# A change to a kernel

A Trainium2 kernel in Tile for eight cores. Each change is traced through the code before it is run; then its result is given, and at the end why.

## The inputs

From the reference program:

~~~python
kernel_name = 'mk_perceiver_d1_seqx_r4_b5f8c8'
~~~

The reference program's inputs, by name, type and shape, before any split over the cores:

~~~text
x: bfloat16 [64, 32, 256]
ctx_768: bfloat16 [64, 257, 192]
L0_xattn_Wq: bfloat16 [256, 256]
L0_xattn_bq: bfloat16 [256]
L0_xattn_Wk: bfloat16 [192, 256]
L0_xattn_bk: bfloat16 [256]
L0_xattn_Wv: bfloat16 [192, 256]
L0_xattn_bv: bfloat16 [256]
L0_xattn_Wo: bfloat16 [256, 256]
L0_xattn_bo: bfloat16 [256]
L0_attn_W: bfloat16 [256, 256]
L0_attn_proj: bfloat16 [256]
L0_attn_concat_w: bfloat16 [256, 512]
L0_attn_concat_b: bfloat16 [256]
L0_ffn_Wg: bfloat16 [8, 256]
L0_ffn_W1: bfloat16 [8, 1024, 256]
L0_ffn_b1: bfloat16 [8, 1024]
L0_ffn_Wo: bfloat16 [256, 512]
L0_ffn_bo: bfloat16 [256]
~~~

## The kernel

This version passes the check below.

~~~python
import ml_dtypes
import numpy as np
import concourse.bass as bass
import concourse.tile as tile
from concourse import mybir
F32 = mybir.dt.float32
BF = mybir.dt.bfloat16
U32 = mybir.dt.uint32
I32 = mybir.dt.int32
AF = mybir.ActivationFunctionType
OP = mybir.AluOpType
EN = mybir.EngineType
GROUPS = [list(range(8))]
NEG = -1e30
def input_shard_spec():
    ax = ("core_a", "core_b", "hbm")
    return {
        "x": (ax, None, None),
        "ctx_768": (ax, None, None),
        "L0_ffn_W1": (ax, None, None),
        "L0_ffn_b1": (ax, None),
        "L0_ffn_Wo": (ax, None),
        "L0_attn_concat_w": (ax, None),
    }
def _table():
    b = np.zeros((128, 408), np.float32)
    p = np.arange(128)
    def tt(i):
        return 8 * ((i // 8) % 8) + 2 * ((i % 8) // 2) + i // 64
    b[:, 0:128] = np.eye(128)
    b[:, 128:136] = np.where(p[:, None] // 16 == np.arange(8)[None, :], 0.25, 0.0)
    pn = ((p % 32) // 2) * 8 + (p // 32) * 2 + p % 2
    b[p, 136 + pn] = 1.0
    t, al = tt(p), p % 2
    b[:, 264:392] = np.where((t[None, :] < t[:, None]) & (al[None, :] == al[:, None]), 0.0, NEG)
    b[:, 392:396] = np.where((p[:, None] // 16) % 4 == np.arange(4)[None, :], 0.25, 0.0)
    b[:, 396:404] = np.arange(8)[None, :]
    b[:, 404] = -0.5
    b[:, 405] = 1.0
    b[:, 406] = t >= 2
    b[:, 407] = t < 2
    return b.astype(ml_dtypes.bfloat16)
def kernel(tc, ins, outs):
    nc = tc.nc
    x, ctxd = ins["x"], ins["ctx_768"]
    out = outs[0]
    V, S, T, P, SY = nc.vector, nc.scalar, nc.tensor, nc.gpsimd, nc.sync
    btd = nc.inline_tensor(_table(), name="btab")
    with tc.sbuf_pool(name="sb", bufs=1) as sb, tc.sbuf_pool(name="wk", bufs=3) as wk:
        def bank(pool, tag, bufs, dt):
            return pool.tile([128, 512 if dt == F32 else 1024], dt, tag=tag, name=tag, bufs=bufs)
        zf = sb.tile([128, 512], BF, name="zf")
        V.memset(zf[:], 0.0)
        pp1 = tc.psum_pool(name="ps1", bufs=1)
        pp = pp1.__enter__()
        def tp():
            return bank(pp, "D", 3, BF)
        def mm():
            return bank(pp, "D", 3, F32)
        def act():
            return bank(pp, "A", 4, F32)
        fillers = [pp]
        def keep_busy(n, cols=128):
            t = bank(fillers[0], "fill", 1, F32)
            for _ in range(n):
                T.matmul(t[:, 0:cols], zf[:, 0:128], zf[:, 0:cols], start=True, stop=True)
        with tc.manual_schedule(engines={EN.Activation, EN.SP}):
            warm = sb.tile([1, 8], F32, name="warm")
            V.memset(warm[:], 0.0)
            xn = sb.tile([128, 2, 256], BF, name="xn")
            for h in range(2):
                (SY, S)[h].dma_start(out=xn[:, h], in_=x[:, :, :].rearrange("(b s) q c -> s b q c", s=2)[h])
            idb = sb.tile([128, 408], BF, name="idb")
            SY.dma_start(out=idb[:], in_=btd[:, :])
            ident = idb[:, 0:128]
            ind8 = idb[:, 128:136]
            perm = idb[:, 136:264]
            cmask = idb[:, 264:392]
            onec = idb[:, 405:406]
            rows = sb.tile([4, 128], BF, name="rows")
            rows2 = sb.tile([4, 128], BF, name="rows2")
            ctx = sb.tile([128, 8, 384], BF, name="ctx")
            def load_ctx(h):
                SY.dma_start(out=ctx[:, 4 * h:4 * h + 4],
                             in_=ctxd[:, 0:256, :].rearrange("(b s) (p k) c -> s p b (k c)", k=2, s=2)[h])
            wq = sb.tile([128, 2, 256], BF, name="wq")
            S.dma_start(out=wq[:], in_=ins["L0_xattn_Wq"][:, :].rearrange("(k p) n -> p k n", p=128))
            for i, nm in enumerate(("L0_xattn_bq", "L0_xattn_bk")):
                S.dma_start(out=rows[2 * i:2 * i + 2, :], in_=ins[nm][:].rearrange("(a b) -> a b", b=128))
            load_ctx(0)
            wkv1 = sb.tile([128, 2, 2, 256], BF, name="wkv1")
            wkv2 = sb.tile([128, 2, 256], BF, name="wkv2")
            def load_kv(i, nm):
                w = ins[nm][:, :]
                S.dma_start(out=wkv1[:, i], in_=bass.AP(w.tensor, w.offset, [[256, 128], [64 * 256, 2], [1, 256]]))
            load_kv(0, "L0_xattn_Wk")
            ctail = sb.tile([8, 192], BF, name="ctail")
            w1n = sb.tile([128, 2, 4, 256], BF, name="w1n")
            SY.dma_start(out=w1n[:], in_=ins["L0_ffn_W1"][0, :, :].rearrange("(a p h) d -> p a h d", a=2, h=4))
            load_kv(1, "L0_xattn_Wv")
            b1n = sb.tile([128, 2, 4], BF, name="b1n")
            wos = sb.tile([32, 512], BF, name="wos")
            S.dma_start(out=wos[:], in_=ins["L0_ffn_Wo"][:, :])
            cws = sb.tile([32, 512], BF, name="cws")
            S.dma_start(out=cws[:], in_=ins["L0_attn_concat_w"][:, :])
            S.activation(warm[:], warm[:], AF.Exp)
            load_ctx(1)
            wg = sb.tile([8, 256], BF, name="wg")
            def late_loads():
                P.dma_start(out=b1n[:], in_=ins["L0_ffn_b1"][0, :].rearrange("(a p h) -> p a h", a=2, h=4))
                P.dma_start(out=ctail[:], in_=ctxd[:, 256, :])
                for i, nm in enumerate(("L0_xattn_bv", "L0_attn_proj")):
                    P.dma_start(out=rows2[2 * i:2 * i + 2, :], in_=ins[nm][:].rearrange("(a b) -> a b", b=128))
                P.dma_start(out=wg[:], in_=ins["L0_ffn_Wg"][:, :])
            wox = sb.tile([128, 2, 256], BF, name="wox")
            SY.dma_start(out=wox[:], in_=ins["L0_xattn_Wo"][:, :].rearrange("(k p) n -> p k n", p=128))
            brow = sb.tile([128, 3, 256], BF, name="brow")
            wat = sb.tile([128, 2, 256], BF, name="wat")
            def load_brow(i, nm):
                SY.dma_start(out=brow[:, i], in_=ins[nm][:].rearrange("(o n) -> o n", o=1).to_broadcast([128, 256]))
            load_brow(0, "L0_xattn_bo")
            SY.dma_start(out=wat[:], in_=ins["L0_attn_W"][:, :].rearrange("(k p) n -> p k n", p=128))
            load_brow(1, "L0_ffn_bo")
            load_brow(2, "L0_attn_concat_b")
        ft = sb.tile([128, 16], F32, name="ft")
        iota8 = ft[:, 4:12]
        mhalf = sb.tile([128, 1], F32, name="mhalf")
        V.memset(mhalf[:], -0.5)
        def layernorm(src, dst, n):
            st = wk.tile([128, 2, 6], F32, name="st")
            mv = [wk.tile([128, 2], F32, name=f"mv_{i}") for i in range(n)]
            rs = [wk.tile([128, 1], F32, name=f"rs_{i}") for i in range(n)]
            for i in range(n):
                V.bn_stats(st[:, i], src[:, i])
                V.bn_aggr(mv[i][:], st[:, i])
                V.tensor_scalar(mv[i][:, 1:2], mv[i][:, 1:2], 1e-5, None, OP.add)
                P.tensor_tensor(rs[i][:], mv[i][:, 1:2], mhalf[:], OP.pow)
            for i in range(n):
                V.tensor_scalar(dst[:, i], src[:, i], mv[i][:, 0:1], rs[i][:], OP.subtract, OP.mult)
        cols = sb.tile([128, 8], F32, name="cols")
        xl = sb.tile([128, 2, 256], BF, name="xl")
        xlT = sb.tile([128, 2, 256], BF, name="xlT")
        qT = sb.tile([128, 2, 256], BF, name="qT")
        qbd = sb.tile([128, 2, 4, 256], BF, name="qbd")
        def query_norm():
            layernorm(xn, xl, 2)
            V.tensor_copy(ft[:], idb[:, 392:408])
        def query_flip():
            t = tp()
            for s in range(2):
                for k in range(2):
                    T.transpose(t[:, k * 256 + s * 128:k * 256 + s * 128 + 128], xl[:, s, k * 128:k * 128 + 128], ident)
            V.tensor_copy(xlT[:].rearrange("p a b -> p (a b)"), t[:, 0:512])
        qm = []
        def query_proj():
            m = mm()
            qm.append(m)
            for f in range(2):
                for k in range(2):
                    T.matmul(m[:, f * 256:f * 256 + 256], wq[:, k, f * 128:f * 128 + 128], xlT[:, k, :], start=(k == 0), stop=(k == 1))
        def query_store():
            for f in range(2):
                S.activation(qT[:, f], qm[0][:, f * 256:f * 256 + 256], AF.Identity, bias=cols[:, f:f + 1])
        def spread(i):
            V.tensor_copy(wkv2[0:64, i], wkv1[64:128, i, 1])
            V.tensor_copy(wkv2[64:128, i], wkv1[0:64, i, 0])
        def query_blocks():
            for h in range(4):
                V.tensor_scalar(qbd[:, :, h, :], qT[:], ft[:, h:h + 1], None, OP.mult)
        cT1 = sb.tile([128, 2, 8, 128], BF, name="cT1")
        cT2 = sb.tile([128, 8, 128], BF, name="cT2")
        kT = sb.tile([128, 2, 2, 8, 128], BF, name="kT")
        vv = sb.tile([128, 8, 2, 16, 17], BF, name="vv")
        pT = sb.tile([128, 8, 2, 2, 2, 4, 32], BF, name="pT")
        rall = sb.tile([128, 2, 256], BF, name="rall")
        ys = [sb.tile([128, 256], BF, name=f"ys{s}") for s in range(2)]
        def keys(s):
            b0 = 4 * s
            t = tp()
            for k in range(2):
                for b in range(4):
                    T.transpose(t[:, k * 512 + b * 128:k * 512 + b * 128 + 128], ctx[:, b0 + b, k * 256:k * 256 + 128], ident)
            V.tensor_copy(cT1[:, :, b0:b0 + 4, :], t[:].rearrange("p (k b n) -> p k b n", k=2, b=4))
        def keys_mid(s):
            b0 = 4 * s
            t = tp()
            for b in range(4):
                T.transpose(t[:, b * 128:b * 128 + 128], ctx[:, b0 + b, 128:256], ident)
            if s == 0:
                T.transpose(t[:, 512:516], rows[:, :], ident[0:4, 0:4])
                V.tensor_copy(cols[:, 0:4], t[:, 512:516])
                V.tensor_copy(cT2[:, b0:b0 + 4, :], t[:, 0:512].rearrange("p (b n) -> p b n", b=4))
            else:
                V.tensor_copy(cT2[:, b0:b0 + 4, :], t[:, 0:512].rearrange("p (b n) -> p b n", b=4))
        def key_proj(s, f, engs):
            b0 = 4 * s
            ms = [act(), act()]
            for i in range(2):
                for k in range(2):
                    if i == f:
                        T.matmul(ms[k][:], wkv1[:, 0, k, f * 128:f * 128 + 128], cT1[:, k, b0:b0 + 4, :], start=(i == 0), stop=(i == 1))
                    else:
                        T.matmul(ms[k][:], wkv2[64 * k:64 * k + 64, 0, f * 128:f * 128 + 128], cT2[64 * k:64 * k + 64, b0:b0 + 4, :],
                                 start=(i == 0), stop=(i == 1))
            for k in range(2):
                dst, src, bias = kT[:, f, k, b0:b0 + 4, :], ms[k][:].rearrange("p (b n) -> p b n", b=4), cols[:, 2 + f:3 + f]
                if engs[k] is S:
                    S.activation(dst, src, AF.Identity, bias=bias)
                else:
                    V.tensor_scalar(dst, src, bias, None, OP.add)
        def scores(b):
            sc = [act(), act()]
            for k in range(2):
                for f in range(2):
                    for g in range(2):
                        T.matmul(sc[g][:, (2 * k + f) * 128:(2 * k + f) * 128 + 128],
                                 kT[64 * g:64 * g + 64, f, k, b, :],
                                 qbd[64 * g:64 * g + 64, f, :, b * 32:b * 32 + 32], start=True, stop=True)
            for g in range(2):
                S.activation(pT[:, b, g].rearrange("p b c d e -> p (b c d e)"), sc[g][:], AF.Exp)
        def values(b, between=None):
            ms = [mm(), mm()]
            for j in range(2):
                for i in range(2):
                    for k in range(2):
                        o = ms[k][:, j * 256:j * 256 + 256]
                        if i == j:
                            T.matmul(o, cT1[:, k, b + j, :], wkv1[:, 1, k, :], start=(i == 0), stop=(i == 1))
                        else:
                            T.matmul(o, cT2[64 * k:64 * k + 64, b + j, :], wkv2[64 * k:64 * k + 64, 1, :], start=(i == 0), stop=(i == 1))
                if j == 0 and between is not None:
                    scores(between)
            for k in range(2):
                V.tensor_copy(vv[:, b:b + 2, k, :, 0:16], ms[k][:].rearrange("p (b h d) -> p b h d", b=2, h=16))
        oo = [sb.tile([128, 16, 16], BF, name=f"oo{s}") for s in range(2)]
        otl = [sb.tile([128, 16, 17], BF, name=f"otl{s}") for s in range(2)]
        okf = [sb.tile([128, 16], F32, name=f"okf{s}") for s in range(2)]
        oks = [sb.tile([128, 16], F32, name=f"oks{s}") for s in range(2)]
        okc = [sb.tile([128, 1], F32, name=f"okc{s}") for s in range(2)]
        okb = sb.tile([128, 2], BF, name="okb")
        oki = sb.tile([1, 1], I32, name="oki")
        def check():
            m = mm()
            for s in range(2):
                T.matmul(m[0:1, 0:1], okb[:, s:s + 1], onec, start=(s == 0), stop=(s == 1))
            V.tensor_copy(oki[:], m[0:1, 0:1])
        def tail_values(s):
            b0 = 4 * s
            mt = mm()
            T.matmul(mt[:, 0:256], ct1[:, b0:b0 + 4, :], wkv1[:, 1, 0, :], start=True, stop=False)
            T.matmul(mt[:, 0:256], ct2[:, b0:b0 + 4, :], wkv2[0:64, 1, :], start=False, stop=True)
            V.tensor_copy(vtl[:, s], mt[:, 0:256].rearrange("p (h d) -> p h d", h=16))
        vtl = sb.tile([128, 2, 16, 16], F32, name="vtl")
        def tail_weigh(s):
            P.tensor_tensor(otl[s][:, :, 0:16], vtl[:, s], ptl[:, s].unsqueeze(2).to_broadcast([128, 16, 16]), OP.mult)
            P.tensor_copy(otl[s][:, :, 16], ptl[:, s])
        def attend(s):
            b0 = 4 * s
            mo = mm()
            for b in range(4):
                T.matmul(mo[32 * b:32 * b + 32, 0:272], ident[:, 32 * b:32 * b + 32], otl[s][:].rearrange("p h d -> p (h d)"),
                         start=True, stop=False, tile_position=(0, 32 * b))
            for h in range(16):
                f, g, hh = h // 8, (h // 4) % 2, h % 4
                for k in range(2):
                    for b in range(4):
                        T.matmul(mo[32 * b:32 * b + 32, h * 17:h * 17 + 17], pT[:, b0 + b, g, k, f, hh, :], vv[:, b0 + b, k, h, :],
                                 start=False, stop=(h == 15 and k == 1), tile_position=(0, 32 * b))
            mo3 = mo[:, 0:272].rearrange("p (h d) -> p h d", h=16)
            rden = wk.tile([128, 16], F32, name="rden")
            V.reciprocal(rden[:], mo3[:, :, 16])
            V.tensor_scalar(okf[s][:], mo3[:, :, 16], 1e-20, None, OP.is_ge)
            V.scalar_tensor_tensor(oks[s][:], mo3[:, :, 16], 1e30, okf[s][:], OP.is_le, OP.mult, accum_out=okc[s][:])
            V.tensor_tensor(oo[s][:], mo3[:, :, 0:16], rden[:].unsqueeze(2).to_broadcast([128, 16, 16]), OP.mult)
            V.tensor_copy(okb[:, s:s + 1], okc[s][:])
        oTs = [sb.tile([128, 2, 16, 4, 2], BF, name=f"oT{s}") for s in range(2)]
        def project(s):
            t = tp()
            for f in range(2):
                T.transpose(t[:, f * 128:f * 128 + 128], oo[s][:, 8 * f:8 * f + 8, :], ident)
            oT = oTs[s]
            for f in range(2):
                V.tensor_scalar(oT[:, f], t[:, f * 128:f * 128 + 128].rearrange("p (b s a) -> p s b a", b=4, a=2), cols[:, 4 + f:5 + f], None, OP.add)
        def project_out(s):
            oT = oTs[s]
            my = mm()
            for f in range(2):
                T.matmul(my[:, 0:256], oT[:, f], wox[:, f, :], start=(f == 0), stop=False)
            T.matmul(my[:, 0:256], perm, xn[:, s], start=False, stop=True)
            V.tensor_tensor(ys[s][:], my[:, 0:256], brow[:, 0, :], OP.add)
        pack = sb.tile([128, 2304], BF, name="pack")
        w1m = sb.tile([128, 2, 4, 256], BF, name="w1m")
        wall = sb.tile([128, 8, 2304], BF, name="wall")
        def w1_shift():
            for a in range(2):
                for h in range(4):
                    eng = P if a == 1 and h > 1 else V
                    eng.tensor_scalar(w1m[:, a, h], w1n[:, a, h], w1n[:, a, h, 255:256], None, OP.subtract)
            P.tensor_copy(w1m[:, :, :, 255], b1n[:])
        def w1_flip(k):
            t = tp()
            for a in range(2):
                for h in range(4):
                    T.transpose(t[:, a * 512 + h * 128:a * 512 + h * 128 + 128], w1m[:, a, h, k * 128:k * 128 + 128], ident)
            V.tensor_copy(pack[:, k * 1024:k * 1024 + 1024], t[:])
        def small_flip():
            t = tp()
            for c in range(4):
                T.transpose(t[:, c * 32:c * 32 + 32], cws[:, c * 128:c * 128 + 128], ident[0:32, 0:32])
            for h in range(4):
                T.transpose(t[:, 128 + h * 32:160 + h * 32], wos[:].rearrange("d (p h) -> d h p", h=4)[:, h, :], ident[0:32, 0:32])
            V.tensor_copy(pack[:, 2048:2304], t[:, 0:256])
        def send_weights():
            with tc.collective(replica_groups=GROUPS, shared_outs=[wall[:]], sems=1, stream="w") as cc:
                cc.remote_dma_broadcast_einops(wall[:], pack[:], remote_sem=cc.sems[0], repeat="R p f -> S p R f")
                cc.wait_inc(cc.sems[0], 16, acquire=[wall[:]])
        ct1 = sb.tile([128, 8, 32], BF, name="ct1")
        ct2 = sb.tile([64, 8, 32], BF, name="ct2")
        ktl = sb.tile([128, 2, 8], BF, name="ktl")
        prod = sb.tile([128, 2, 8, 32], BF, name="prod")
        ptl = sb.tile([128, 2, 16], F32, name="ptl")
        cts = sb.tile([128, 2, 8], BF, name="cts")
        def tail_flip():
            t2 = tp()
            T.transpose(t2[:, 0:8], ctail[:, 0:128], ident[0:8, 0:8])
            T.transpose(t2[0:64, 8:16], ctail[:, 128:192], ident[0:8, 0:8])
            V.tensor_copy(cts[:, 0], t2[:, 0:8])
            V.tensor_copy(cts[0:64, 1], t2[0:64, 8:16])
            for dst, src in ((ct1[:], cts[:, 0]), (ct2[:], cts[0:64, 1])):
                n = dst.shape[0]
                P.tensor_copy(dst.rearrange("p (s b) q -> p s b q", s=2),
                              src.rearrange("p (b s) -> p s b", s=2).unsqueeze(3).to_broadcast([n, 2, 4, 32]))
        def tail_keys():
            m = mm()
            for f in range(2):
                T.matmul(m[:, f * 8:f * 8 + 8], wkv1[:, 0, 0, f * 128:f * 128 + 128], cts[:, 0], start=True, stop=False)
                T.matmul(m[:, f * 8:f * 8 + 8], wkv2[0:64, 0, f * 128:f * 128 + 128], cts[0:64, 1], start=False, stop=True)
            for f in range(2):
                V.tensor_scalar(ktl[:, f], m[:, f * 8:f * 8 + 8].rearrange("p (b s) -> p s b", s=2), cols[:, 2 + f:3 + f], None, OP.add)
            for f in range(2):
                P.tensor_tensor(prod[:, f], qT[:, f].rearrange("p (b q) -> p b q", q=32),
                                ktl[:, f].unsqueeze(2).to_broadcast([128, 8, 32]), OP.mult)
        def tail_scores():
            m = mm()
            for s in range(2):
                for f in range(2):
                    T.matmul(m[:, s * 16 + f * 8:s * 16 + f * 8 + 8], prod[:, f, 4 * s:4 * s + 4, :], ind8, start=True, stop=True)
            S.activation(ptl[:].rearrange("p s h -> p (s h)"), m[:, 0:32], AF.Exp)
        prep = sb.tile([128, 2, 128], BF, name="prep")
        wgm = sb.tile([8, 256], BF, name="wgm")
        wgT = sb.tile([128, 2, 8], BF, name="wgT")
        def gate_shift():
            V.tensor_scalar(wgm[:], wg[:], wg[:, 255:256], None, OP.subtract)
            V.memset(wgm[:, 255:256], 0.0)
        def small_prep():
            t = tp()
            T.transpose(t[:, 16:20], rows2[:, :], ident[0:4, 0:4])
            for k in range(2):
                T.transpose(t[:, k * 8:k * 8 + 8], wgm[:, k * 128:k * 128 + 128], ident[0:8, 0:8])
            V.tensor_copy(cols[:, 4:8], t[:, 16:20])
            V.tensor_copy(wgT[:].rearrange("p a b -> p (a b)"), t[:, 0:16])
            V.tensor_copy(prep[:], cols[:, 6:8].unsqueeze(2).to_broadcast([128, 2, 128]))
        with tc.manual_schedule(engines={EN.PE, EN.DVE, EN.Activation, EN.Pool}):
            keep_busy(10, 512)
            query_norm()
            late_loads()
            P.memset(vv[:, :, :, :, 16:17], 1.0)
            query_flip()
            spread(0)
            keys(0)
            query_proj()
            keys_mid(0)
            query_store()
            key_proj(0, 0, (S, V))
            query_blocks()
            key_proj(0, 1, (S, S))
            keys(1)
            scores(0)
            spread(1)
            w1_shift()
            keys_mid(1)
            w1_flip(0)
            scores(1)
            w1_flip(1)
            small_flip()
            tail_flip()
            send_weights()
            values(0)
            key_proj(1, 0, (V, V))
            scores(2)
            gate_shift()
            key_proj(1, 1, (V, S))
            scores(3)
            tail_keys()
            values(2, 4)
            tail_scores()
            tail_values(0)
            tail_weigh(0)
            values(4, 5)
            attend(0)
            scores(6)
            tail_values(1)
            tail_weigh(1)
            values(6, 7)
            small_prep()
            project(0)
            attend(1)
            project_out(0)
            project(1)
            check()
            project_out(1)
        good = nc.values_load(oki[0:1, 0:1], min_val=0, max_val=4096)
        with tc.If(good < 4096, preferred_fallthrough_block=False):
            for b in range(8):
                s, bl = b // 4, b % 4
                for f in range(2):
                    for g in range(2):
                        r = slice(64 * g, 64 * g + 64)
                        qc = wk.tile([128, 4, 32], BF, name="qc")
                        V.tensor_copy(qc[r], qbd[r, f, :, b * 32:b * 32 + 32])
                        sc = act()
                        for k in range(2):
                            T.matmul(sc[:, k * 128:k * 128 + 128], qc[r].rearrange("p a b -> p (a b)"), kT[r, f, k, b, :], start=True, stop=True)
                        T.matmul(sc[:, 256:257], qc[r].rearrange("p a b -> p (a b)"), ktl[r, f, b:b + 1], start=True, stop=True)
                        sl = wk.tile([128, 257], F32, name="sl")
                        V.tensor_scalar(sl[:], sc[:, 0:257], 10000.0, -10000.0, OP.min, OP.max)
                        nm = wk.tile([128, 1], F32, name="nmx")
                        V.tensor_reduce(nm[:], sl[:], mybir.AxisListType.X, OP.max, negate=True)
                        pe = wk.tile([128, 257], BF, name="pe")
                        S.activation(pe[:], sl[:], AF.Exp, bias=nm[:])
                        t = tp()
                        for k in range(2):
                            T.transpose(t[:, k * 128:k * 128 + 128], pe[:, k * 128:k * 128 + 128], ident)
                            V.tensor_copy(pT[:, b, g, k, f].rearrange("p a b -> p (a b)"), t[:, k * 128:k * 128 + 128])
                        for hh in range(4):
                            h = f * 8 + g * 4 + hh
                            V.tensor_copy(ptl[32 * bl:32 * bl + 32, s, h:h + 1], pe[32 * hh:32 * hh + 32, 256:257])
            for s in range(2):
                tail_weigh(s)
                attend(s)
                project(s)
                project_out(s)
        with tc.collective(replica_groups=GROUPS, shared_outs=[rall[:]], sems=1) as cc:
            for s in range(2):
                cc.remote_dma_broadcast_einops(rall[64 * s:64 * s + 64], ys[s][:], remote_sem=cc.sems[0],
                                               rearrange="R (S t q) c -> S (R q) t c", sizes={"t": 2})
            cc.wait_inc(cc.sems[0], 32, acquire=[rall[:]])
        pp1.__exit__(None, None, None)
        pp2 = tc.psum_pool(name="ps2", bufs=1)
        pq = pp2.__enter__()
        fillers[0] = pq
        def chain_bank(s, dt=F32):
            return bank(pq, f"c{s}", 1, dt)
        def ring():
            return bank(pq, "A", 5, F32)
        def normalise(src, dst):
            st = wk.tile([128, 6], F32, name="st1")
            mv = wk.tile([128, 2], F32, name="mv1")
            rs = wk.tile([128, 1], F32, name="rs1")
            V.bn_stats(st[:], src)
            V.bn_aggr(mv[:], st[:])
            V.tensor_scalar(mv[:, 1:2], mv[:, 1:2], 1e-5, None, OP.add)
            P.tensor_tensor(rs[:], mv[:, 1:2], mhalf[:], OP.pow)
            yield
            V.tensor_scalar(dst, src, mv[:, 0:1], rs[:], OP.subtract, OP.mult)
        def flip_rows(s, src, dst, on_act=False):
            t = chain_bank(s, BF)
            for k in range(2):
                T.transpose(t[:, k * 128:k * 128 + 128], src[:, k * 128:k * 128 + 128], ident)
            if on_act:
                S.activation(dst[:].rearrange("p a b -> p (a b)"), t[:, 0:256], AF.Copy)
            else:
                V.tensor_copy(dst[:].rearrange("p a b -> p (a b)"), t[:, 0:256])
        def over_time(s, res):
            xa = sb.tile([128, 256], BF, name=f"xa{s}")
            yield from normalise(rall[:, s], xa[:])
            yield
            xaT = sb.tile([128, 2, 128], BF, name=f"xaT{s}")
            flip_rows(s, xa, xaT)
            r2 = sb.tile([128, 256], F32, name=f"r2{s}")
            P.tensor_scalar(r2[:], xa[:], ft[:, 15:16], None, OP.mult)
            P.tensor_tensor(r2[:], r2[:], rall[:, s], OP.add)
            yield
            m = chain_bank(s)
            for f in range(2):
                for k in range(2):
                    T.matmul(m[:, f * 128:f * 128 + 128], wat[:, k, f * 128:f * 128 + 128], xaT[:, k, :], start=(k == 0), stop=(k == 1))
            hp = sb.tile([128, 2, 128], BF, name=f"hp{s}")
            S.activation(hp[:].rearrange("p a b -> p (a b)"), m[:, 0:256], AF.Tanh)
            yield
            yv = sb.tile([128, 256], BF, name=f"yv{s}")
            my = ring()
            om = ring()
            def context_values():
                for k in range(2):
                    T.matmul(my[:, 0:256], xaT[:, k, :], wall[:, :, 2112 + k * 32:2144 + k * 32], start=(k == 0), stop=(k == 1))
                S.activation(yv[:], my[:, 0:256], AF.Copy)
            def own_part():
                T.matmul(om[:, 0:256], ident, brow[:, 2, :], start=True, stop=False)
                for k in range(2):
                    T.matmul(om[:, 0:256], xaT[:, k, :], wall[:, :, 2048 + k * 32:2080 + k * 32], start=False, stop=False)
            m = chain_bank(s)
            T.matmul(m[:, 0:128], ident, cmask, start=True, stop=False)
            for k in range(2):
                T.matmul(m[:, 0:128], prep[:, k, :], hp[:, k, :], start=False, stop=(k == 1))
            mx = sb.tile([128, 1], F32, name=f"mx{s}")
            V.tensor_reduce(mx[:], m[:, 0:128], mybir.AxisListType.X, OP.max, negate=True)
            at = sb.tile([128, 128], BF, name=f"at{s}")
            rsum = sb.tile([128, 1], F32, name=f"rsum{s}")
            S.activation(at[:], m[:, 0:128], AF.Exp, bias=mx[:], accum_out=rsum[:])
            yield
            if s == 0:
                context_values()
                own_part()
            yield
            V.reciprocal(rsum[:], rsum[:])
            an = sb.tile([128, 128], BF, name=f"an{s}")
            V.tensor_scalar(an[:], at[:], rsum[:], None, OP.mult)
            yield
            if s:
                context_values()
                own_part()
            t = chain_bank(s, BF)
            T.transpose(t[:, 0:128], an[:], ident)
            aT = sb.tile([128, 128], BF, name=f"aT{s}")
            V.tensor_copy(aT[:], t[:, 0:128])
            yield
            T.matmul(om[:, 0:256], aT[:], yv[:], start=False, stop=True)
            x3 = sb.tile([128, 256], F32, name=f"x3{s}")
            ot = sb.tile([128, 256], F32, name=f"ot{s}")
            S.activation(ot[:], om[:, 0:256], AF.Tanh, scale=ft[:, 14:15])
            if s:
                S.activation(warm[:], warm[:], AF.Sigmoid)
            yield
            V.tensor_tensor(x3[:], ot[:], r2[:], OP.add)
            yield
            xf = sb.tile([128, 256], BF, name=f"xf{s}")
            yield from normalise(x3[:], xf[:])
            V.memset(xf[:, 255:256], 1.0)
            yield
            xfT = sb.tile([128, 2, 128], BF, name=f"xfT{s}")
            flip_rows(s, xf, xfT, on_act=(s == 0))
            x3b = sb.tile([128, 256], F32, name=f"x3b{s}")
            P.tensor_tensor(x3b[:], x3[:], brow[:, 1, :], OP.add)
            yield
            m = chain_bank(s)
            for k in range(2):
                T.matmul(m[:, 0:8], xfT[:, k, :], wgT[:, k, :], start=(k == 0), stop=(k == 1))
            res[s] = (xfT, x3b, None)
            yield
            m8 = sb.tile([128, 8], F32, name=f"m8{s}")
            i8 = sb.tile([128, 8], U32, name=f"i8{s}")
            V.max(m8[:], m[:, 0:8])
            ge = sb.tile([128, 8], F32, name=f"ge{s}")
            zz = sb.tile([128, 1], F32, name=f"zz{s}")
            i2 = sb.tile([128, 2], F32, name=f"i2{s}")
            first = sb.tile([128, 8], F32, name=f"first{s}")
            second = sb.tile([128, 8], F32, name=f"second{s}")
            nm = sb.tile([128, 1], F32, name=f"nm{s}")
            V.tensor_scalar(nm[:], m8[:, 0:1], -1.0, None, OP.mult)
            up = sb.tile([128, 8], F32, name=f"up{s}")
            dn = sb.tile([128, 8], F32, name=f"dn{s}")
            S.activation(up[:], m8[:], AF.Sigmoid, bias=nm[:])
            S.activation(dn[:], m8[:], AF.Sigmoid, bias=m8[:, 0:1], scale=-1.0)
            V.max_index(i8[:], m8[:], m[:, 0:8])
            V.tensor_copy(i2[:], i8[:, 0:2])
            V.tensor_scalar(first[:], iota8, i2[:, 0:1], None, OP.is_equal)
            V.tensor_scalar(second[:], iota8, i2[:, 1:2], None, OP.is_equal)
            yield
            V.reciprocal(dn[:], dn[:])
            V.scalar_tensor_tensor(ge[:], up[:], 1.0, dn[:], OP.mult, OP.mult, accum_out=zz[:])
            s12 = sb.tile([128, 1], F32, name=f"s12{s}")
            V.scalar_tensor_tensor(s12[:], zz[:], 1e-9, ge[:, 0:1], OP.mult, OP.add)
            V.tensor_tensor(s12[:], s12[:], ge[:, 1:2], OP.add)
            V.scalar_tensor_tensor(second[:], second[:], ge[:, 1:2], first[:], OP.mult, OP.add)
            V.reciprocal(s12[:], s12[:])
            cb = sb.tile([128, 8], F32, name=f"comb{s}")
            V.tensor_scalar(cb[:], second[:], s12[:], None, OP.mult)
            res[s] = (xfT, x3b, cb)
        queue = []
        held = [[], []]
        def expert_mm(s, e):
            xfT = res[s][0]
            ab = [ring(), ring()]
            for h in (1, 0):
                for k in range(2):
                    T.matmul(ab[1 - h][:], xfT[:, k, :], wall[:, e, k * 1024 + h * 512:k * 1024 + h * 512 + 512],
                             start=(k == 0), stop=(k == 1))
            queue.append((s, e, ab))
        def expert_gate():
            s, e, ab = queue.pop(0)
            sg = wk.tile([128, 512], BF, name="sg")
            S.activation(sg[:], ab[0][:], AF.Sigmoid)
            gg = wk.tile([128, 512], BF, name="gg", bufs=8)
            V.scalar_tensor_tensor(gg[:], ab[1][:], res[s][2][:, e:e + 1], sg[:], OP.mult, OP.mult)
            return s, e, gg
        def add(eng, p, q):
            d = wk.tile([128, 512], BF, name="sum", bufs=6)
            eng.tensor_tensor(d[:], p[:], q[:], OP.add)
            return d
        def total(s, e, gg):
            h = held[s]
            h.append(gg)
            if e % 2 and (s == 0 or e < 4):
                h[-2:] = [add(P, h[-2], h[-1])]
            elif e == 5:
                h[-2:] = [add(V, h[-2], h[-1])]
            if e == 3 and s == 0:
                h[-2:] = [add(P, h[-2], h[-1])]
            elif e == 6 and s == 0:
                h[:2] = [add(V, h[0], h[1])]
        gats = [sb.tile([64, 8, 2, 256], BF, name=f"gat{s}") for s in range(2)]
        yos = [sb.tile([128, 256], BF, name=f"yo{s}") for s in range(2)]
        def finish_flip(s):
            gT = sb.tile([128, 4, 128], BF, name=f"gT{s}")
            if s == 0:
                t = chain_bank(s, BF)
                for h in range(4):
                    T.transpose(t[:, h * 128:h * 128 + 128], held[s][0][:, h * 128:h * 128 + 128], ident)
                V.tensor_copy(gT[:].rearrange("p a b -> p (a b)"), t[:, 0:512])
            else:
                ts = [chain_bank(0), chain_bank(1)]
                for t in ts:
                    T.matmul(t[:, 0:256], zf[:, 0:128], zf[:, 0:256], start=True, stop=False)
                for i, h in [(i, h) for i in range(4) for h in range(4)]:
                    T.matmul(ts[h // 2][:, (h % 2) * 128:(h % 2) * 128 + 128], held[s][i][:, h * 128:h * 128 + 128], ident,
                             start=False, stop=(i == 3 and h % 2 == 1))
                S.activation(gT[:, 0:2].rearrange("p a b -> p (a b)"), ts[0][:, 0:256], AF.Copy)
                V.tensor_copy(gT[:, 2:4].rearrange("p a b -> p (a b)"), ts[1][:, 0:256])
            return gT
        def finish_proj(s, gT):
            ms = [chain_bank(0)] if s == 0 else [ring(), ring()]
            n = 256 // len(ms)
            for hs in ((0, 1), (2, 3)):
                for i, m in enumerate(ms):
                    for h in hs:
                        w = wall[:, i * n // 32:(i + 1) * n // 32, 2176 + h * 32:2208 + h * 32]
                        T.matmul(m[:, 0:n], gT[:, h], w, start=(h == 0), stop=(h == 3))
            return ms
        def finish_sum(s, ms):
            n = 256 // len(ms)
            for i, m in enumerate(ms):
                V.tensor_tensor(yos[s][:, i * n:i * n + n], m[:, 0:n], res[s][1][:, i * n:i * n + n], OP.add)
        def give(s):
            n = 4 if s else 2
            w = 64 // n
            parts = [gats[s][w * i:w * i + w] for i in range(n)]
            dst = out[:, :, :].rearrange("(q u) (j v a) c -> u v q j (a c)", u=2, v=2, a=2)
            with tc.collective(replica_groups=GROUPS, shared_outs=parts, sems=n) as cc:
                for i in range(n):
                    cc.remote_dma_broadcast_einops(parts[i], yos[s][2 * w * i:2 * w * i + 2 * w], remote_sem=cc.sems[i],
                                                   repeat="R (t a) f -> S t R a f", sizes={"a": 2})
                for i in range(n):
                    cc.wait_inc(cc.sems[i], 16, acquire=[parts[i]])
            for i in range(n):
                eng = SY if s == 0 or i % 2 == 0 else S
                q = w * i % 32
                eng.dma_start(out=dst[w * i // 32, s][q:q + w], in_=parts[i].rearrange("q j a c -> q j (a c)"))
        with tc.manual_schedule(engines={EN.PE, EN.DVE, EN.Activation, EN.Pool}):
            res = [None, None]
            gens = [over_time(0, res), over_time(1, res)]
            def advance(steps):
                for i in steps:
                    next(gens[int(i)], None)
            advance("0101010101" "01" "0100" "11")
            keep_busy(8, 512)
            advance("0010" "1" "000")
            expert_mm(0, 0)
            advance("0")
            late = None
            order = [(s, e) for s in range(2) for e in range(8)]
            for i, (s, e) in enumerate(order):
                if i + 1 < len(order):
                    expert_mm(*order[i + 1])
                if i == 10:
                    held[0][:] = [add(V, *held[0])]
                if i == 11:
                    gT = finish_flip(0)
                if i == 12:
                    m0 = finish_proj(0, gT)
                done = expert_gate()
                if late:
                    total(*late)
                late = done
                if i in (0, 2, 3, 4, 5):
                    advance("1")
                if i == 12:
                    finish_sum(0, m0)
                    give(0)
                    held[1][:2] = [add(P, *held[1][:2])]
            total(*late)
            gT = finish_flip(1)
            m1 = finish_proj(1, gT)
            finish_sum(1, m1)
            give(1)
        pp2.__exit__(None, None, None)
~~~

## The check

Each version is built for the chip and then run in the instruction-level simulator with its race detector on. The run must end, and the outputs must be finite and agree with the reference within bounds. A version can fail by a data race, a semaphore race, a deadlock, NaN or inf, wrong values, a read of memory that it has not written, or a refusal by the build. The simulator fills memory that was never written with NaN and refuses most reads of bytes that still belong to an earlier tile. Tile gives a tile its slot at its first write; tiles of one tag take their slots in the order in which the code first writes them, while other ready work may be reordered; a deadlock over slots is found when the kernel is built. The race detector takes semaphore waits and drains, with what follows from them, as order. Queue order serves between TensorE's matmuls and transposes, except in the row-tile case below; on another engine it does not order a compute instruction's write after an earlier compute instruction's read, whatever the distance. It also counts as data races, when nothing orders them, two engines on one PSUM bank and 32-partition quadrant, reads included; two matmuls from different row tiles of one tiling mode into one bank and quadrant; and two Pool instructions in which different Q7 cores both read or both write the same 16 partitions, the cores being counted from each operand's start partition. A wait on an engine's compute instruction covers its earlier compute instructions. Most reads of SBUF or PSUM bytes last written under another tensor's name are refused, padding included.

## Change 1, to the kernel above

~~~diff
--- before.py
+++ after.py
@@ -374,25 +374,23 @@
             key_proj(0, 0, (S, V))
             query_blocks()
             key_proj(0, 1, (S, S))
+            spread(1)
             keys(1)
             scores(0)
-            spread(1)
+            keys_mid(1)
             w1_shift()
-            keys_mid(1)
+            values(0, 1)
+            key_proj(1, 0, (S, S))
             w1_flip(0)
-            scores(1)
+            scores(2)
             w1_flip(1)
             small_flip()
             tail_flip()
             send_weights()
-            values(0)
-            key_proj(1, 0, (V, V))
-            scores(2)
             gate_shift()
-            key_proj(1, 1, (V, S))
-            scores(3)
+            key_proj(1, 1, (S, S))
             tail_keys()
-            values(2, 4)
+            values(2, 3)
             tail_scores()
             tail_values(0)
             tail_weigh(0)
~~~

### Trace

1. The diff, hunk by hunk (one hunk, in order).
 - `spread(1)` moves from after `scores(0)` to before `keys(1)`; it touches `wkv1[:,1]` and `wkv2[:,1]`.
 - `keys_mid(1)` moves ahead of `w1_shift()`; it takes one tag "D" bank and writes `cT2[:,4:8]`.
 - `values(0, 1)` replaces both `scores(1)` and the later `values(0)`: two "D" banks, two "A" banks, `vv[:,0:2]`, `pT[:,1]`.
 - `key_proj(1, 0, (S, S))` moves up, with both evacuations on ScalarE. It writes `kT[:,0,:,4:8]`.
 - `scores(2)` now sits between the two `w1_flip` calls.
 - `key_proj(1, 1, (S, S))` replaces `(V, S)`.
 - The separate `scores(3)` goes, and `values(2, 4)` becomes `values(2, 3)`.

2. Is `spread(1)` safe so early? It reads `wkv1[:, 1]`, loaded by `load_kv(1, "L0_xattn_Wv")` on the Activation queue, and writes `wkv2[:, 1]`. `spread(0)` covers only index 0. The DMA is issued in the first block and Tile supplies the wait. Its only readers, the `values` and `tail_values` calls, come later. The new place costs at most a stall on VectorE.

3. Does `values(0, 1)` have its inputs? It reads `cT1[:,k,0:2]` (`keys(0)`), `cT2[...,0:2]` (`keys_mid(0)`), `wkv1[:,1]` and `wkv2[:,1]`. At `j == 0`, `scores(1)` reads `kT[...,1,:]`, written by `key_proj(0,0)` and `key_proj(0,1)`, and `qbd` from `query_blocks()`. All of these are earlier in the text.

4. Can the slots cycle? Tag "A" has 4 banks. Its pairs run `scores(0)`, `scores(1)`, `key_proj(1,0)`, `scores(2)`, `key_proj(1,1)`, `scores(3)`. The third pair reuses the first pair's banks after the two Exp reads of `scores(0)`, which precede on ScalarE. Tag "D" has 3 banks: `keys_mid(1)` takes one, `values(0,1)` two, then `w1_flip(0)` waits for the `cT2` copy of `keys_mid(1)`. VectorE runs that copy before `w1_shift` and the `vv` copies. Every release comes earlier in each queue than the wait on it, so no cycle appears.

5. Is ScalarE for both halves of `key_proj(1, f)` legal? `engs[k] is S` picks `S.activation(dst, src, AF.Identity, bias=bias)`, from PSUM to bf16 SBUF with a [128,1] bias, the form `key_proj(0,1,(S,S))` uses. `cols[:, 2:4]` is written in `keys_mid(0)`. This closes.

6. Which batches get scores? `pT[:, b]` is written on the main path only by the Exp in `scores(b)`. The calls in the new order are `scores(0)`, `values(0, 1)` giving 1, `scores(2)`, `values(2, 3)` giving 3, `values(4, 5)` giving 5, `scores(6)`, and `values(6, 7)` giving 7. The set is {0,1,2,3,5,6,7}. Batch 4 came from `values(2, 4)`, and no remaining line calls `scores(4)`.

7. Who reads `pT[:, 4]`? `attend(0)` has `b0 = 0` and reads batches 0 to 3, all written. `attend(1)` has `b0 = 4`; its trip h=0, k=0, b=0 issues `T.matmul(mo[0:32, 0:17], pT[:, 4, 0, 0, 0, 0, :], vv[:, 4, 0, 0, :], ...)`. `vv[:,4:6]` comes from `values(4, 5)`, but the stationary operand has had no writer. `pT` has its own tile in the `bufs=1` pool, and no memset covers it. All 64 (h,k) trips for b=0 read that block, on every schedule.

8. Does the fallback rescue this? The block under `tc.If(good < 4096)` writes `pT[:, b]` for all eight batches. With NaN in `mo[0:32]`, `okf` compares false, the sum falls below 4096, and the block would recompute batch 4. It stands after `attend(1)` and `check()`, though, since `good` is loaded from `oki`. The unwritten read has already happened, so a later repair cannot undo it.

9. Remaining places: `tail_keys` still follows `tail_flip` and `query_store`, and `tail_values` follows `spread(1)`. `scores(5..7)` read `kT[...,4:8]` after both late key projections. These are sound.

10. Weighing: the reorder itself holds, but batch 4's scores are dropped and `attend(1)` is certain to read unwritten `pT[:, 4]`. The fill there is NaN, so a NaN report is the nearest alternative label; the fallback might mask the final values if nothing stopped earlier. The forecast is a failure by a read of never-written memory.

Verdict before the run: it reads memory that it has not written, or goes out of bounds (chance of passing: 5 in 100).

### Result

The version read memory that it had not written, or went out of bounds.

~~~text
concourse.bass_interp.WorkerFailure: Worker process crashed during simulation: 1 (exit code 1), 2 (exit code 1), 3 (exit code 1), 4 (exit code 1), 5 (exit code 1), 6 (exit code 1), 7 (exit code 1), 8 (exit code 1)
Worker 1 raised RuntimeError: Attempt to read data for sbuf tensor pT_158 (id: 36) accessed memory that's uninitialized
(The other workers' errors are in this exception's `raised`, and on stderr.)
~~~

## Trying a fix

Steps 6 and 7 found the fault: turning `values(2, 4)` into `values(2, 3)` left batch 4 without a `scores` call. The message's `sbuf tensor pT_158 (id: 36)`, called `uninitialized`, is the `pT` whose batch 4 `attend(1)` reads. The repair adds `scores(4)` after `values(2, 3)`.

~~~diff
--- before.py
+++ after.py
@@ -392,4 +392,5 @@
             tail_keys()
             values(2, 3)
+            scores(4)
             tail_scores()
             tail_values(0)
~~~

With `scores(4)` restored, all eight batches of `pT` have a writer before `attend(0)` or `attend(1)`. It follows both late key projections. Its two "A" banks reuse those of `key_proj(1, 1, (S, S))`, whose ScalarE reads come earlier, so the four slots should not cycle. No tile is added, and the "D" sequence is untouched. The main risk is a fault in the moved lines that the crash hid; the order recounted there appears sound. Chance of passing: 91 in 100.

The patched version passed the check.

The run confirms that the one missing call was the whole fault: with `scores(4)` restored the patched version passes, though it was not run on a chip. The patch cures the fault and keeps every line of the change. In the patch `scores(4)` stands by itself, where the kernel before the change ran it between the two halves of `values(2, 4)`. The forecast's "No tile is added" holds only for storage: the call takes two more tiles from the four existing slots of tag "A". The code also allows it after `tail_weigh(0)`.

## Why change 1 failed

The check decides the case: it refuses a matmul's read of memory that was never written, whatever a later block would do with the bytes. Before the change, `values(2, 4)` passed 4 on as `between`, so batch 4 was scored ahead of `attend(1)`.

On a chip the matmul would accumulate whatever SBUF held. The fallback may or may not then recompute: stale finite bytes can satisfy `check()` and leave wrong outputs (not run).

The trace in hindsight. Step 6 decided it, by listing the scored batches and finding 4 absent; step 7 tied the gap to `attend(1)`. Step 7 is false in "All 64 (h,k) trips for b=0": 16 heads times 2 halves give 32. Step 10's open doubt is settled: the run stopped at the read, and the fallback did not mask it. Steps 2 to 5 and 9 name no second fault, and the patched version passes with every line of the change kept and `scores(4)` added.

To carry over. When a reorder of an unrolled schedule changes an index that a helper passes on, such as `between` in `values`, list every index the producer is called with and compare it with the range that the consumer loops over.
